# A change to a kernel

A Trainium2 kernel in Tile. Each change is traced through the code before it is run; then its result is given, and at the end why.

## The inputs

The reference program's inputs, by name, type and shape:

~~~text
x: float32 [16, 112, 256]
ctx_1024: float32 [16, 375, 256]
mask_BxS2_bf1: bool [16, 375]
mask_1x1xSxS2_ik1: int32 [1, 1, 112, 375]
g_xattn: float32 [4]
g_ffn: float32 [4]
L0_xattn_wq: float32 [256, 256]
L0_xattn_bq: float32 [256]
L0_xattn_wk: float32 [256, 256]
L0_xattn_bk: float32 [256]
L0_xattn_wv: float32 [256, 256]
L0_xattn_bv: float32 [256]
L0_xattn_ln_g: float32 [256]
L0_xattn_ln_b: float32 [256]
L0_xattn_kan_base_w: float32 [256, 256]
L0_xattn_kan_spline_w: float32 [256, 256, 8]
L0_xattn_kan_spline_scaler: float32 [256, 256]
L0_ffn_Wq: float32 [256, 256]
L0_ffn_routers: float32 [255, 256]
L0_ffn_leaf_keys: float32 [256, 256]
L0_ffn_leaf_values: float32 [256, 256]
L0_ffn_Wout_w: float32 [256, 256]
L0_ffn_Wout_b: float32 [256]
L1_xattn_Wq: float32 [1024, 256]
L1_xattn_Wkv: float32 [2048, 256]
L1_xattn_Wout: float32 [256, 1024]
L1_xattn_b_out: float32 [256]
L1_ffn_w1: float32 [8, 256, 128]
L1_ffn_b1: float32 [8, 128]
L1_ffn_w2: float32 [8, 128, 256]
L1_ffn_b2: float32 [8, 256]
L1_ffn_centroids: float32 [8, 256]
L1_ffn_w_route: float32 [8, 256]
L2_xattn_Wq: float32 [256, 256]
L2_xattn_bq: float32 [256]
L2_xattn_Wk: float32 [256, 256]
L2_xattn_bk: float32 [256]
L2_xattn_Wv: float32 [256, 256]
L2_xattn_bv: float32 [256]
L2_xattn_Wo: float32 [256, 256]
L2_xattn_bo: float32 [256]
L2_ffn_ln_w: float32 [256]
L2_ffn_Wg: float32 [256, 8]
L2_ffn_bg: float32 [8]
L2_ffn_W1a: float32 [8, 256, 1024]
L2_ffn_b1a: float32 [8, 1024]
L2_ffn_W1b: float32 [8, 256, 1024]
L2_ffn_b1b: float32 [8, 1024]
L2_ffn_W2: float32 [8, 1024, 256]
L2_ffn_b2: float32 [8, 256]
L3_xattn_Wq: float32 [256, 256]
L3_xattn_bq: float32 [256]
L3_xattn_Wk: float32 [256, 256]
L3_xattn_bk: float32 [256]
L3_xattn_Wv: float32 [256, 256]
L3_xattn_bv: float32 [256]
L3_xattn_Wo: float32 [256, 256]
L3_xattn_bo: float32 [256]
L3_ffn_w1: float32 [8, 704, 256]
L3_ffn_w2: float32 [8, 256, 704]
L3_ffn_w3: float32 [8, 704, 256]
L3_ffn_new_w1: float32 [1, 704, 256]
L3_ffn_new_w2: float32 [1, 256, 704]
L3_ffn_new_w3: float32 [1, 704, 256]
L3_ffn_gate_weight: float32 [8, 256]
L3_ffn_new_gate_weight: float32 [1, 256]
L3_ffn_gate_bias: float32 [1]
~~~

## The kernel

This version passes the check below. Parts that the changes do not touch are left out, as marked.

~~~python
from contextlib import ExitStack
import numpy as np
import concourse.bacc as bacc
import concourse.bass as bass
import concourse.tile as tile
from concourse import mybir
from concourse._compat import with_exitstack
from concourse.bass_utils import run_bass_kernel_spmd
from concourse.masks import make_identity, make_upper_triangular
F32 = mybir.dt.float32
U8 = mybir.dt.uint8
BF16 = mybir.dt.bfloat16
# ... lines 13 to 15 left out
AX = mybir.AxisListType
PSUM = bass.MemoryType.PSUM
P = 128
NB, S, KV, D = 16, 112, 375, 256
KC = 125
T = NB * S
NT = T // P
HT = NT // 2
GT = 4 * S
LN_EPS = 1e-5
MASKED = 2.0 ** 50
FMAX = 3.4028234663852886e38
FEPS = 1.1920928955078125e-07
E1, E2, E3 = 8, 8, 9
# ... lines 30 to 38 stand in the diff
    at = 0
    for name, n in [
        ("bq0", 2), ("bk0", 2), ("lng", 2), ("lnb", 2), ("b1", 8),
        ("bqA", 4), ("bqB", 4), ("bkC", 4), ("lnw", 2), ("b1a", 64), ("b1b", 64),
        ("bqP", 4), ("bk3", 2), ("wroute", 16), ("wg", 16), ("wgate", 18),
    ]:
        _COLS[name] = (at, n)
        at += n
    return at
NCOL = _col_layout()
_ROWS = {}
def _row_layout():
    at = 0
    for name, n in [
# ... lines 53 to 60 left out
C_CEN = 744
NCON = 752
@with_exitstack
def flamingo_kernel(ctx, tc, a, out):
    nc = tc.nc
    const = ctx.enter_context(tc.tile_pool(name="const", bufs=1))
    wpool = ctx.enter_context(tc.tile_pool(name="wpool", bufs=6))
# ... lines 68 to 71 left out
    def banks(tag):
        return tc.tile_pool(name=f"{tag}ps", bufs=2, space=PSUM)
    def wslot(name):
        return wpool.tile([P, 2048], F32, tag="w", name=name)
    def load_w(name, src=None):
        t = wslot(name)
        src = a[name] if src is None else src
# ... lines 79 to 89 left out
    x = const.tile([P, NT, D], F32, name="x")
# ... lines 91 to 93 left out
    rows = const.tile([P, NROW], F32, name="rows")
    nc.scalar.dma_start(rows, a["rows"].partition_broadcast(P))
    cols = const.tile([P, NCOL], F32, name="cols")
# ... lines 97 to 99 left out
    con = const.tile([P, NCON], F32, name="con")
    nc.sync.dma_start(con, a["con"])
    e_rows = const.tile([8, 3, D], F32, name="e_rows")
    nc.sync.dma_start(e_rows, a["e_rows"])
    hT = const.tile([P, 2, T], F32, name="hT")
    ident = const.tile([P, P], F32, name="ident")
    make_identity(nc, ident)
    ident_b = const.tile([P, P], BF16, name="ident_b")
    nc.vector.tensor_copy(ident_b, ident)
    def col(name, i=0):
        at, n = _COLS[name]
        return cols[:, at + i:at + i + 1]
    def cmat(name, k, n):
        at, _ = _COLS[name]
        return cols[:, at + k * n:at + (k + 1) * n]
    def row(name, parts=P):
        at, n = _ROWS[name]
        return rows[:parts, at:at + n]
    b2x = const.tile([P, 2, 2], F32, name="b2x")
# ... lines 119 to 127 left out
    mvs = const.tile([P, NT, 2], F32, name="mvs")
    rss = const.tile([P, NT], F32, name="rss")
    gt = const.tile([P, 8], F32, name="gt")
# ... lines 131 to 139 left out
    def inv_sqrt_parts(dst, src, eps, op=ALU.add, pin=free, up=None):
        v = lnp.tile(list(src.shape), F32, tag=f"v{src.shape[1]}", name="v", bufs=2)
        t = lnp.tile(list(src.shape), F32, tag=f"t{src.shape[1]}", name="t", bufs=2)
        def guess():
            if up is None:
# ... lines 145 to 178 left out
    def scaled(n, pin=free, keep=None):
        h = lnp.tile([P, D], F32, tag="h", name=f"h{n}") if keep is None else keep[:, n, :]
        pin(nc.vector.tensor_scalar(
            h, x[:, n, :], mvs[:, n, 0:1], rss[:, n:n + 1], ALU.subtract, ALU.mult
        ))
        return h
    def norm_rows(n, bank, tr=None, act=True, scale_by=None, keep=None, h=None):
        pin = tc.keep_in_program_order if tr else free
        if h is None:
            h = scaled(n, pin, keep)
        tp = bank(f"tp{n}")
        if len(tp.shape) == 2:
            tp = tp[:, :D].rearrange("p (c t) -> p c t", c=2)
        for c in range(2):
            (tr or nc.tensor.transpose)(tp[:, c, :], h[:, c * P:(c + 1) * P], ident)
        if scale_by is not None:
            for c in range(2):
                nc.scalar.activation(
                    hT[:, c, n * P:(n + 1) * P], tp[:, c, :], AF.Identity,
                    scale=col(scale_by, c),
                )
            return
        dst, src = hT[:, :, n * P:(n + 1) * P], tp
# ... lines 202 to 206 left out
    def mm2(dst, lhs, rhs, mm=None):
        for k in range(2):
            (mm or nc.tensor.matmul)(dst, lhs(k), rhs(k), start=(k == 0), stop=(k == 1))
    def spin(dst, n, src=None, mm=None):
        for _ in range(n):
            (mm or nc.tensor.matmul)(
                dst, ident, rows[:, :dst.shape[1]] if src is None else src, start=True, stop=True
            )
    def gated_add(pool, n, ps, g, bias):
        src = ps
        if bias is not None:
            t = pool.tile([P, D], F32, tag="oadd", name=f"oadd{n}", bufs=2)
            nc.vector.tensor_tensor(t, ps, bias, ALU.add)
# ... lines 220 to 222 left out
    def context(pool, tag, b, bufs=2):
# ... lines 224 to 275 left out
    def gated_biases(pool, gates, which):
        gT = pool.tile([8, T], F32, tag="gT", name="gT", bufs=1)
        def turn(n0):
            m = min(4, NT - n0)
            tp = ps_mm(f"gtp{n0}")
            for i in range(m):
                nc.tensor.transpose(tp[:8, i * P:(i + 1) * P], gates[:, n0 + i, :], ident)
            nc.scalar.copy(gT[:, n0 * P:(n0 + m) * P], tp[:8, :m * P])
# ... lines 284 to 291 left out
    def attention8(pool, pp, tag, hd, nu, qb, wq, wk, wv, q_out, k_out, unit_done,
# ... lines 293 to 310 left out
        def kv_tasks(w):
# ... lines 312 to 322 left out
            def v_part(i, act):
                if i == 0:
                    made["v", w] = pool.tile([KC, 3, W], F32, tag="v", name=f"{tag}v{w}", bufs=3)
                ps = bank(f"vps{w}_{i}")
                both(ps[:KC, :W], lambda k: made["cb", b][:, k, i * KC:(i + 1) * KC],
                     lambda k: wv(k, un))
                copy(made["v", w][:, i, :], ps[:KC, :W], act)
            return [lambda act, c=c: k_part(c, act) for c in range(nc_)] + [
                lambda act, i=i: v_part(i, act) for i in range(3)]
        def q_tasks(G):
            n = qb * S
            def q_part(c, act):
# ... lines 335 to 338 left out
                ps = bank(f"qps{G}_{c}")
# ... lines 340 to 345 left out
        def scores(w, half):
            b, un = divmod(w, nu)
            if mask_of is not None and un == 0 and half == 0:
# ... lines 349 to 352 left out
            pe = pool.tile([S, 4, KV], F32, tag="pe", name=f"{tag}pe{w}_{half}", bufs=2)
            made["pe", w, half] = pe
            for p in range(2):
                sc = pp.tile([P, 2, 512], F32, tag="sc", name=f"{tag}sc{w}_{half}{p}", bufs=2)
# ... lines 357 to 361 left out
            for p in range(2):
                sc = made["sc", p]
                mx = pool.tile([S, 2], F32, tag="mx", name=f"{tag}mx{w}_{half}{p}", bufs=3)
                made["mx", p] = mx
                if mask_of is None:
                    pin(nc.vector.tensor_reduce(mx, sc[:S, :, :KV], AX.X, ALU.max, negate=True))
# ... lines 368 to 373 left out
        def exponentials(w, half, p):
            pe, sc, mx = made["pe", w, half], made["sc", p], made["mx", p]
            sums = made["sums", w][:, 4 * half + 2 * p:4 * half + 2 * p + 2]
            for j in range(2):
                e = pe[:, 2 * p + j, :]
                pin(nc.scalar.activation(
                    e, sc[:S, j, :KV] if mask_of is None else e, AF.Exp, bias=mx[:, j:j + 1],
                    scale=1.0 if mask_of is None else -1.0, accum_out=sums[:, j:j + 1],
# ... lines 382 to 389 left out
        def by_keys(w, half, p):
            pe = made["pe", w, half]
            if p == 0:
                made["pT", w, half] = pool.tile(
                    [KC, 4, 3 * S], F32, tag="pT", name=f"{tag}pT{w}_{half}", bufs=2
                )
            pT = made["pT", w, half]
            for h in (2 * p, 2 * p + 1):
                tp = bank(f"tp{w}_{half}{h}")
                for i in range(3):
                    tr(tp[:KC, i * S:(i + 1) * S], pe[:, h, i * KC:(i + 1) * KC], ident[:S, :S])
                copy(pT[:, h, :], tp[:KC, :3 * S], h in by_act)
# ... lines 402 to 419 left out
        for t in (first(bank, tr) if first else []) + q_tasks(0):
# ... lines 421 to 423 left out
        steps = [(w, half) for w in range(units) for half in range(2)]
        group = nu * qb
        for s in range(len(steps) + 1):
            if s < len(steps):
                w, half = steps[s]
# ... lines 429 to 440 left out
            if s < len(steps) and steps[s][1] == 0:
                n = (n + 1) // 2
            todo, late = late[:n], late[n:]
            now = steps[s] if s < len(steps) else None
            for p in range(2):
                if s >= 1:
                    by_keys(*steps[s - 1], p)
# ... lines 448 to 461 left out
            if calm:
                calm.pop(0)()
            if s >= 1:
                late += values(*steps[s - 1])
        for t in late:
            t(False)
    def to_slots(dst, src, second=nc.sync):
        for h in range(8):
            p0 = 32 * (h % 4)
            pin = free if second is nc.sync else pinned
            pin((second if h % 2 else nc.sync).dma_start(dst[p0:p0 + 16, h // 4::2, :], src[16 * h:16 * h + 16, :, :]))
    half_on = [(r // 16) * 16 + (r + 8) % 16 for r in range(32)]
    def rotary_parts(pool, tag, dst, src, cos, sin, sign, pin=free):
# ... lines 475 to 485 left out
    def kv_store(tag):
        k = dram.tile([NB, P, 2, KV], F32, name=f"{tag}ks")
        v = dram.tile([NB, KC, 3, 512], F32, name=f"{tag}vs")
# ... lines 489 to 491 left out
    NB3 = 6
    def keys_and_values3(pool, tag, batches, ahead=0):
        wkv = pool.tile([P, 1024], F32, name=f"{tag}w", bufs=1)
        nc.sync.dma_start(wkv, a["w_l3"][:, 1024:])
        wk, wv = (w3(wkv, i * 512, D) for i in range(2))
        at = _COLS["bk3"][0]
        return keys_and_values(
            pool, tag, lambda k, c: wk[:, k, c * P:(c + 1) * P], lambda k: wv[:, k, :],
            cols[:, at:at + 2], store_kv3, batches, ahead,
        )
    def fill(n=1):
        for _ in range(n):
            if filler:
# ... lines 505 to 511 stand in the diff
        store_queue = nc.scalar if ahead else nc.sync
        cbs = [context(pool, tag, b, ahead) for b in batches] if ahead else []
        def k_part(b, c):
            if c == 0:
                held["cb"] = cbs.pop(0) if ahead else context(pool, tag, b, 3)
                held["kc"] = pool.tile([P, 2, KV], F32, tag="kc", name=f"{tag}kc{b}", bufs=2)
            if fill_pairs:
                if c == 0:
                    held["kp"] = ps_pair(f"{tag}kps{b}")
                ps = held["kp"][:, c, :]
            else:
                ps = ps_pt(f"{tag}kps{b}_{c}")
            kc = held["kc"]
            mm2(ps[:, :KV], lambda k: wk(k, c), lambda k: held["cb"][:, k, :])
            nc.scalar.activation(kc[:, c, :], ps[:, :KV], AF.Identity, bias=bk[:, c:c + 1])
            if c == 1:
                store_queue.dma_start(ks[b], kc)
        def v_part(b, i0, n):
            if fill_pairs:
                if i0 == 0:
                    held["vp"] = ps_pair(f"{tag}vps{b}")
                ps = held["vp"][:, i0 // 2, :]
            else:
                ps = (ps_o if n == 2 else ps_mm)(f"{tag}vps{b}_{i0}")
# ... lines 536 to 542 stand in the diff
            )
            if i0:
                store_queue.dma_start(vs[b], vt.rearrange("p i h e -> p i (h e)"))
        todo = []
        for b in batches:
            todo += [lambda b=b: k_part(b, 0), lambda b=b: k_part(b, 1),
                     lambda b=b: v_part(b, 0, 2), lambda b=b: v_part(b, 2, 1)]
        return todo
    empty = const.tile([P, D], F32, name="empty")
    nc.vector.memset(empty, 0.0)
    def query_slots(pool, tag):
        return pool.tile([P, 4, T], F32, name=f"{tag}qT", bufs=1)
    def zero_slots(qT, G):
        pinned(nc.vector.memset(qT[:, :, G * GT:(G + 1) * GT], 0.0))
    def k_tiles(pool, tag):
        return [pool.tile([P, 4, KV], F32, name=f"{tag}kT{i}", bufs=1) for i in range(3)]
    def v_tiles(pool, tag):
        return [pool.tile([KC, 3, 512], F32, name=f"{tag}v{i}", bufs=1) for i in range(3)]
# ... lines 561 to 569 left out
    def query_group(pool, tag, qT, wq, q_out, G, ps=None, mm=None, later=None):
        qc = pool.tile([P, 2, GT], F32, tag="qc", name=f"{tag}qc{G}", bufs=2)
        if ps is None:
            ps = ps_pair(f"{tag}qps{G}")
        for c in range(2):
            mm2(ps[:, c, :GT], lambda k: wq(k, c), lambda k: hT[:, k, G * GT:(G + 1) * GT], mm)
# ... lines 576 to 578 left out
        if later is None:
# ... lines 580 to 583 left out
    def moments_at(*at):
        return lambda *_: moments(*at, pinned)
    def roots_at(*at):
        return lambda *_: roots(*at, pinned)
    hs = {}
    def scaled_at(n):
        return lambda *_: hs.update({n + i: scaled(n + i, pinned) for i in range(2)})
    def rows_at(n, m=2, scale_by=None):
        def task(room, three, mm, tr):
            ps = room()
            for i in range(m):
                norm_rows(n + i, lambda _: ps[:, 2 * i:2 * i + 2, :], tr, scale_by=scale_by,
                          h=hs.pop(n + i))
        return task
    both = const.tile([P, NT, 16], F32, name="both")
    class Outcome:
        def __init__(self, wo, g, rms, scale_by, w, E, bias, store, with_x):
            self.wo, self.g, self.rms, self.scale_by = wo, g, rms, scale_by
            self.w, self.E, self.bias, self.store, self.with_x = w, E, bias, store, with_x
        def add(self, n, ps, mm=None, pin=free):
            for i in range(2):
                for c in range(2):
                    mm2(ps[:, 2 * i + c, :], lambda k: hT[:, k, (n + i) * P:(n + i + 1) * P],
# ... lines 607 to 614 left out
        def route(self, n, ps, mm=None, pin=free):
# ... lines 616 to 622 left out
            pin(nc.vector.tensor_tensor(
                both[:, n:n + 2, :E], ps[:, :32].rearrange("p (i e) -> p i e", i=2)[:, :, :E],
                self.bias.unsqueeze(1).to_broadcast([P, 2, E]), ALU.add,
            ))
        def tasks(self, at, to, behind, bias):
            for n, at_n in zip(range(0, NT - 2, 2), at):
# ... lines 629 to 631 left out
                todo = [bias[n // 2], moments_at(n, 1), moments_at(n + 1, 1)]
                todo += [lambda n=n, i=i: self.part(n, i, pinned) for i in range(4)]
                todo += [lambda n=n + i: self.scale(n, pinned) for i in range(2)]
                for i, t in enumerate(todo):
                    s = add_at + 1 + min(i, 7)
                    behind.setdefault(min(s, 64 + i // 3), []).append(t)
                for i, s in enumerate(rows):
                    m = 2 // len(rows)
                    to.setdefault(s, []).append(rows_at(n + i, m, self.scale_by))
# ... lines 641 to 646 left out
        def rest(self, tag, bias):
# ... lines 648 to 650 left out
            bias[n // 2]()
            moments(n, 2)
            roots(n, 2, rms=self.rms)
            for i in range(n, n + 2):
                self.scale(i)
                norm_rows(i, ps_pt, scale_by=self.scale_by, h=hs.pop(i))
            self.route(n, ps_o(f"{tag}r"))
    def attention16(pool, pp, tag, qT, kTs, vs_, store, nm=None, maskT=None, tasks=({}, {}, {}), spins=(0, 0)):
        units = 4 * NB
        between, amid, behind = tasks
# ... lines 661 to 669 left out
        tiles = {}
# ... lines 671 to 676 left out
        def scores(u):
# ... lines 678 to 686 left out
            if nm is None:
                pinned(nc.vector.tensor_reduce(mx[:, :, 16], sc[:S, :, :KV], AX.X, ALU.min))
            else:
                for j in range(4):
                    ms = pool.tile([S, KV], F32, tag="ms", name=f"{tag}ms{u}_{j}", bufs=2)
# ... lines 692 to 696 left out
        def queries_above(u):
            b, gr = divmod(u, 4)
            qa = pool.tile([P, S], F32, tag="qa", name=f"{tag}qa{u}", bufs=3)
            nc.vector.tensor_tensor(
                qa, mi[:, M_MX:M_MX + S], qT[:, gr, cols_of(b)], ALU.subtract
            )
            tiles["qa", u] = qa
        def by_keys(r):
# ... lines 705 to 707 left out
            if maskT is not None:
                for i in range(n):
                    mm(st[:KC, i, :3 * S], ident_b[:KC, :KC], maskT, start=True, stop=False)
            for c in range(3):
                for i, h in enumerate(heads):
                    kT, qa, p0 = kTs[h // 16 % 3], tiles["qa", h // 4], 32 * (h % 4)
                    mm(st[:KC, i, c * S:(c + 1) * S],
                       kT[p0:p0 + 32, h // 4 % 4, c * KC:(c + 1) * KC], qa[p0:p0 + 32, :],
                       start=maskT is None, stop=maskT is None or c == 2)
            pT = pool.tile([KC, 3, 3 * S], F32, tag="pT", name=f"{tag}pT{r}", bufs=4)
            nc.scalar.activation(pT[:, :n, :], st[:KC, :n, :3 * S], AF.Exp)
# ... lines 719 to 732 left out
        def normalise(u):
# ... lines 734 to 739 left out
            nc.vector.tensor_tensor(
                o.rearrange("p (h e) -> p h e", h=4), p3[:, :, :16],
                sums.unsqueeze(2).to_broadcast([S, 4, 16]), ALU.mult,
# ... lines 743 to 755 left out
        for s in range(units + 6):
# ... lines 757 to 759 left out
            def three():
                return pp.tile([P, 3, 512], F32, tag="sT", name=f"{tag}bt{s}_{len(tiles)}", bufs=1)
            def free_bank():
                if "free" not in tiles:
                    tiles["free"] = pp.tile([P, 4, 512], F32, tag="sS", name=f"{tag}fr", bufs=1)
                    tiles["next"] = 0
                tiles["next"] += 1
                return tiles["free"][:, tiles["next"] % 4, :].rearrange("p (c t) -> p c t", c=4)
# ... lines 768 to 799 left out
            for t in behind.get(s, ()):
# ... lines 801 to 807 left out
    def outcome_bias(pool, tag, wo, bv_at, bias, g):
        bvc = pool.tile([P, 2], F32, name=f"{tag}bvc", bufs=1)
        nc.sync.dma_start(bvc, a["rows"][bv_at:bv_at + D].rearrange("(c p) -> p c", p=P))
        ps = ps_mm(f"{tag}bias")
        mm2(ps[:, :D], lambda k: bvc[:, k:k + 1].to_broadcast([P, P]), lambda k: wo[:, k, :])
        brow = pool.tile([P, D], F32, name=f"{tag}brow", bufs=1)
        nc.vector.tensor_tensor(brow, ps[:, :D], row(bias), ALU.add)
        nc.vector.tensor_scalar(brow, brow, g, None, ALU.mult)
        def add(n0):
            m = min(2, NT - n0)
            xs = x[:, n0:n0 + m, :]
            pinned(nc.vector.tensor_tensor(
                xs, xs, brow.unsqueeze(1).to_broadcast([P, m, D]), ALU.add
            ))
        return [lambda n0=n0: add(n0) for n0 in range(0, NT, 2)]
    ones_b = const.tile([P, P], BF16, name="ones_b")
    nc.vector.memset(ones_b, 1.0)
    tri_b = const.tile([P, P], BF16, name="tri_b")
    make_upper_triangular(nc, tri_b, 1.0, diag=False)
    token_no = const.tile([P, NT], F32, name="token_no")
    nc.gpsimd.iota(
        token_no, [[P, NT]], base=0, channel_multiplier=1, allow_small_or_imprecise_dtypes=True,
    )
    less_T = const.tile([P, NT], F32, name="less_T")
    nc.vector.tensor_scalar(less_T, token_no, float(T), None, ALU.subtract)
    count = const.tile([P, P], F32, name="count")
    nc.gpsimd.iota(
        count, [[1, P]], base=0, channel_multiplier=0, allow_small_or_imprecise_dtypes=True,
    )
    down = const.tile([P, E3], F32, name="down")
    nc.vector.tensor_scalar(down, count[:, :E3], -1.0, float(E3), ALU.mult, ALU.add)
# ... lines 839 to 846 stand in the diff
        nc.gpsimd.dma_start(rs[T:, :], empty)
# ... lines 848 to 855 stand in the diff
        nc.vector.tensor_copy(sel.rearrange("p e n -> p n e"), two)
        sel2 = sel.rearrange("p e n -> p (e n)")
        what = small([P, 2, 2 * NT], "what")
        prod = small([P, 2, NT, n_e], "prod")
        nc.vector.tensor_tensor(
            prod, one, gates.unsqueeze(1).to_broadcast([P, 2, NT, n_e]), ALU.mult
        )
        nc.vector.tensor_reduce(
            what[:, 1, :].rearrange("p (k n) -> p k n", k=2), prod, AX.X, ALU.add
        )
        cp, tp = ps_pt(f"{tag}cp"), ps_pt(f"{tag}tp")
        w = n_e * NT
        nc.tensor.matmul(cp[:, :w], tri_b, sel2, start=True, stop=True)
        nc.tensor.matmul(tp[:, :w], ones_b, sel2, start=True, stop=True)
        tot = small([P, n_e, NT], "tot")
        nc.scalar.copy(tot.rearrange("p e n -> p (e n)"), tp[:, :w])
        if not filler:
            spin(ps_o(f"{tag}spin")[:, :w], 30, tot.rearrange("p e n -> p (e n)"))
        upto = small([P, n_e, NT], "upto")
        nc.vector.tensor_tensor_scan(
# ... lines 876 to 904 stand in the diff
            ALU.mult,
        )
        nc.vector.tensor_reduce(pos, prod, AX.X, ALU.add)
        posi, lo_i, hi_i = (small([P, 2, NT], n, I32) for n in ("posi", "lo_i", "hi_i"))
        lo, hi = small([P, 2, NT], "lo"), small([P, 2, NT], "hi")
        nc.vector.tensor_copy(posi, pos)
        nc.vector.tensor_scalar(hi_i, posi, 7, None, ALU.logical_shift_right)
        nc.vector.tensor_copy(hi, hi_i)
        nc.vector.scalar_tensor_tensor(lo, hi, -float(P), pos, ALU.mult, ALU.add)
        at_hi = small([P, 2 * NT, nt], "at_hi")
        nc.vector.tensor_tensor(
            at_hi, hi.rearrange("p k n -> p (k n)").unsqueeze(2).to_broadcast([P, 2 * NT, nt]),
            count[:, :nt].unsqueeze(1).to_broadcast([P, 2 * NT, nt]), ALU.is_equal,
        )
        nc.vector.scalar_tensor_tensor(
            what[:, 0, :].rearrange("p (k n) -> p k n", k=2), lo, -1.0,
            less_T.unsqueeze(1).to_broadcast([P, 2, NT]), ALU.mult, ALU.add,
        )
        val = small([P, 2 * NT, 2, nt], "val")
        nc.vector.tensor_tensor(
            val, at_hi.unsqueeze(2).to_broadcast([P, 2 * NT, 2, nt]),
            what.rearrange("p j t -> p t j").unsqueeze(3).to_broadcast([P, 2 * NT, 2, nt]),
            ALU.mult,
        )
        at_lo = small([P, 2 * NT, P], "at_lo")
        for k in range(2):
            nc.vector.tensor_tensor(
                at_lo[:, k * NT:(k + 1) * NT, :], lo[:, k, :].unsqueeze(2).to_broadcast([P, NT, P]),
                count.unsqueeze(1).to_broadcast([P, NT, P]), ALU.is_equal,
            )
        ps = ps_mm(f"{tag}slot")
        for i in range(2 * NT):
            nc.tensor.matmul(
                ps[:, :2 * nt], at_lo[:, i, :], val[:, i].rearrange("p j s -> p (j s)"),
                start=(i == 0), stop=(i == 2 * NT - 1),
            )
        if filler:
            fill(len(filler))
# ... lines 943 to 957 stand in the diff
        )
        gs = small([P, nt], "gslot", F32, keep)
        nc.scalar.copy(gs, ps[:, nt:2 * nt])
        return ei, tok, gs
    def expert_blocks(
        pool, keep, tag, n_e, weights, chunks, biased, ei, tok, gs, dst, scale_by=None, hooks=None,
# ... lines 964 to 1049 stand in the diff
    with tc.tile_pool(name="yT", bufs=1) as yTp:
        yT = yTp.tile([P, 2, T], F32, name="yT")
        wq, wk, wv, wbase = (w3(w_l0, i * 512, D) for i in range(4))
        with tc.tile_pool(name="l0x", bufs=2) as pool:
            bqv = pool.tile([P, 2], F32, name="bqv", bufs=1)
            at = _ROWS["bv0"][0]
            nc.scalar.dma_start(bqv, a["rows"][at:at + D].rearrange("(c p) -> p c", p=P))
            nc.vector.tensor_tensor(
                bqv, bqv, cols[:, _COLS["bq0"][0]:_COLS["bq0"][0] + 2], ALU.add
            )
            res = {}
            ends = {0: 3, 4: 7, 8: 11, 12: 14, 15: 15}
            y = pool.tile([S, NB, D], F32, name="y", bufs=1)
            ready, calm, made0 = [], [], []
            ymv = pool.tile([S, NB, 2], F32, name="ymv", bufs=1)
            yrs = pool.tile([S, NB], F32, name="yrs", bufs=1)
            def q_out0(dst, ps, c, G, act):
                if c == 0:
                    res[G] = pool.tile([P, 2, GT], F32, tag="res", name=f"res{G}", bufs=2)
                tc.keep_in_program_order(
                    nc.scalar.activation(res[G][:, c, :], ps, AF.Identity, bias=bqv[:, c:c + 1])
                )
                return nc.vector.tensor_scalar(
                    dst, ps, col("bq0", c), 1.0 / 16.0, ALU.add, ALU.mult
                )
            def k_out0(dst, ps, c, act):
                if act:
                    return nc.scalar.activation(dst, ps, AF.Identity, bias=col("bk0", c))
                return nc.vector.tensor_scalar(dst, ps, col("bk0", c), None, ALU.add)
            def unit_done0(b, un, po, sums, bank, mm, tr):
# ... lines 1080 to 1083 left out
                def by_queries(act):
# ... lines 1085 to 1091 left out
                    pin(nc.vector.tensor_tensor(
                        y[:, b, :].rearrange("p (h e) -> p h e", h=8),
                        ps[:S, :D].rearrange("p (h e) -> p h e", h=8),
                        sums.unsqueeze(2).to_broadcast([S, 8, 32]), ALU.mult,
# ... lines 1096 to 1098 left out
                    for f, last in ends.items():
                        if last == b:
# ... lines 1101 to 1112 left out
            def rows_of_y(b0, b1):
                for b in range(b0, b1):
                    tc.keep_in_program_order(nc.vector.tensor_scalar(
                        y[:, b, :], y[:, b, :], ymv[:, b, 0:1], yrs[:, b:b + 1],
                        ALU.subtract, ALU.mult,
                    ))
                    ready.append(lambda act, b=b: turned_y(b))
            def turned_y(b):
                bank, tr = made0
                tp = bank(f"ytp{b}")
                for c in range(2):
                    tr(tp[:, c * S:(c + 1) * S], y[:, b, c * P:(c + 1) * P], ident[:S, :S])
                for c in range(2):
                    tc.keep_in_program_order(nc.vector.tensor_scalar(
                        yT[:, c, b * S:(b + 1) * S], tp[:, c * S:(c + 1) * S],
                        col("lng", c), col("lnb", c), ALU.mult, ALU.add,
# ... lines 1129 to 1131 left out
            behind = [(4, 5, 6), (7, 8), (9, 10), (11, 12), (13,)]
            def norm0(w, bank, tr):
                some = range(4) if w < 0 else behind[w] if w < len(behind) else ()
                return [lambda act, n=n: norm_rows(n, bank, tr, act=n < 4) for n in some]
            with tc.tile_pool(name="a0ps", bufs=1, space=PSUM) as pp:
                attention8(
# ... lines 1138 to 1140 left out
                    first=lambda bank, tr: norm0(-1, bank, tr), extra=norm0, calm=calm,
# ... lines 1142 to 1149 left out
        for c in range(2):
            sp3 = w_sp[c].rearrange("p (j o) -> p j o", j=8)
            scl = w_scl[:, c * D:(c + 1) * D].unsqueeze(1).to_broadcast([P, 8, D])
# ... lines 1153 to 1168 left out
        with tc.tile_pool(name="kan", bufs=2) as pool:
            two_col = pool.tile([P, 1], F32, name="two_col", bufs=1)
            nc.vector.memset(two_col, 2.0)
            for t0 in range(0, T, 256):
                acc = ps_pair(f"kan{t0}")
                yb = yT[:, :, t0:t0 + 256]
                def add_terms(src, w, first, last):
                    for i in range(2):
                        for c in range(2):
                            nc.tensor.matmul(
                                acc[:, i, :D], src[:, c, i * P:(i + 1) * P], w(c),
                                start=(first and c == 0), stop=(last and c == 1),
                            )
                sl = pool.tile([P, 2, 256], F32, tag="silu", name=f"silu{t0}")
                nc.scalar.activation(sl, yb, AF.Silu)
                add_terms(sl, lambda c: wbase[:, c, :], True, False)
                for j in range(8):
                    u = pool.tile([P, 512], F32, tag="u", name=f"u{t0}_{j}", bufs=3)
                    nc.scalar.activation(
                        u.rearrange("p (c t) -> p c t", c=2), yb, AF.Abs,
                        bias=con[:, C_CEN + j:C_CEN + j + 1], scale=2.5,
                    )
                    ab = pool.tile([P, 2, 512], F32, tag="ab", name=f"ab{t0}_{j}", bufs=3)
                    nc.vector.tensor_scalar(ab[:, 1, :], u, -1.0, 0.0, ALU.add, ALU.min)
                    nc.scalar.activation(ab[:, 0, :], u, AF.Relu, bias=two_col, scale=-1.0)
                    sq = pool.tile([P, 2, 512], F32, tag="sq", name=f"sq{t0}_{j}", bufs=2)
                    nc.scalar.activation(sq, ab, AF.Square)
                    nc.vector.tensor_tensor(ab, ab, sq, ALU.mult)
                    sp = pool.tile([P, 2, 256], F32, tag="sp", name=f"sp{t0}_{j}", bufs=3)
                    nc.vector.scalar_tensor_tensor(
                        sp.rearrange("p c t -> p (c t)"), ab[:, 1, :], 4.0, ab[:, 0, :],
# ... lines 1200 to 1207 left out
    all3 = {
        n: dram.tile([E3, *a["new_" + n].shape], F32, name=f"all_{n}") for n in ("w1", "w3", "w2")
# ... lines 1210 to 1219 left out
    with tc.tile_pool(name="l0f", bufs=1) as pool:
        for half in range(2):
# ... lines 1222 to 1224 left out
            for s0 in range(0, HT * P, GT):
                for c in range(2):
                    ps = ps_mm(f"fqp{half}_{s0}_{c}")
                    at = half * HT * P + s0
                    mm2(ps[:, :GT], lambda k: wq[:, k, c * P:(c + 1) * P],
# ... lines 1230 to 1256 left out
            for c in range(2):
                for n0 in range(0, HT, 4):
                    m = min(4, HT - n0)
                    tp = ps_pt(f"ltp{half}_{c}_{n0}")
# ... lines 1261 to 1290 left out
    for k in range(2):
        tp = ps_mm(f"ctp{k}")
# ... lines 1293 to 1301 left out
    with tc.tile_pool(name="l1x", bufs=2) as pool, tc.tile_pool(
        name="a1ps", bufs=1, space=PSUM
    ) as pp:
# ... lines 1305 to 1320 left out
        def key_rotations(pool):
# ... lines 1322 to 1328 left out
            held = {}
            def start(b, c):
                held[b, c] = pool.tile([P, KV], F32, tag="kraw", name=f"kraw{b}_{c}", bufs=3)
                nc.gpsimd.dma_start(held[b, c], store_kv2[0][b, :, c, :])
            def turn(b, c):
                k = held[b, c]
                for part in rotary_parts(
                        pool, f"k{b}_{c}", k, k, tabs[:, 0, :], tabs[:, 1, :], 1.0, pinned):
                    part()
                nc.gpsimd.dma_start(kr_store[b, :, c, :], k)
            todo, halves = [], [(b, c) for b in range(NB) for c in range(2)]
            for h in halves[:2]:
                start(*h)
            for i, h in enumerate(halves):
                ahead = halves[i + 2:i + 3]
# ... lines 1344 to 1352 left out
        oT1, added, turned = {}, [], []
# ... lines 1354 to 1388 left out
    w2 = load_w("w_l1e2").rearrange("p (e n) -> p e n", e=E1)
# ... lines 1390 to 1425 left out
    with tc.tile_pool(name="l1f", bufs=2) as pool:
# ... lines 1427 to 1440 left out
        for e, t0, tn in [(e, *b) for e in range(late) for b in BLOCKS] + [
# ... lines 1442 to 1444 left out
            hid = pool.tile([P, 512], F32, tag="hid", name=f"e1d{e}_{t0}", bufs=3)
# ... lines 1446 to 1473 left out
    with tc.tile_pool(name="l2x", bufs=2) as pool:
# ... lines 1475 to 1491 left out
        amid, behind = {10: [rows_at(8)], 13: [rows_at(10)], 16: [rows_at(12)]}, later_tiles()
# ... lines 1493 to 1496 left out
        with tc.tile_pool(name="a2ps", bufs=1, space=PSUM) as pp:
# ... lines 1498 to 1506 left out
    with tc.tile_pool(name="l2k", bufs=1) as keep:
        with tc.tile_pool(name="l2r", bufs=2) as pool:
# ... lines 1509 to 1512 left out
            ei, tok, gs = dispatch(pool, keep, "d2", one, two, gates, E2)
# ... lines 1514 to 1533 left out
        some = q_at.tile([P, S], F32, name="some", bufs=1)
# ... lines 1535 to 1557 left out
        def weights2(e, b):
# ... lines 1559 to 1563 left out
            bias = biases.tile([P, 2, 1, 8], F32, tag="bias", name=f"bias2_{b}")
            nc.sync.dma_start(bias, b_src[:, :, bass.ds(e, 1), :])
            wa, wb = (t.rearrange("p (k n) -> p k n", k=2) for t in ts[:2])
            w2_ = ts[2].rearrange("p (f n) -> p f n", f=8)
            return wa, wb, w2_, lambda j, f: bias[:, j, 0, f:f + 1]
        with tc.tile_pool(name="l2f", bufs=2) as pool:
# ... lines 1570 to 1592 left out
    with tc.tile_pool(name="l3x", bufs=2) as pool:
# ... lines 1594 to 1621 left out
        behind = {s: [scaled_at(n)] for s, n in ((1, 4), (2, 6), (5, 8), (7, 10), (10, 12))}
# ... lines 1623 to 1626 left out
        with tc.tile_pool(name="a3ps", bufs=1, space=PSUM) as pp:
# ... lines 1628 to 1634 left out
    with tc.tile_pool(name="l3k", bufs=1) as keep:
        with tc.tile_pool(name="l3r", bufs=2) as pool:
# ... lines 1637 to 1647 left out
            ei, tok, gs = dispatch(pool, keep, "d3", one, two, sg, E3)
# ... lines 1649 to 1659 left out
        with tc.tile_pool(name="l3f", bufs=2) as pool:
# ... lines 1661 to 1689 left out
    for at, n in ((C_M8, 8), (C_M9, 9)):
# ... lines 1691 to 1786 left out
~~~

## The check

Each version is built for the chip and then run in the instruction-level simulator with its race detector on. The run must end, and the outputs must be finite and agree with the reference within bounds. A version can fail by a data race, a semaphore race, a deadlock, NaN or inf, wrong values, a read of memory that it has not written, or a refusal by the build. The simulator fills memory that was never written with NaN and refuses most reads of bytes that still belong to an earlier tile. Tile gives a tile its slot at its first write; tiles of one tag take their slots in the order in which the code first writes them, while other ready work may be reordered; a deadlock over slots is found when the kernel is built.

## Change 1, to the kernel above

~~~diff
--- before.py
+++ after.py
@@ -30,9 +30,10 @@
 F2 = 1024
 HID = 704
 BK = 256
-def _n_blocks(n_e):
-    return (2 * T - n_e) // BK + n_e
-SURE = 18
+WHOLE = 13
+HALVES = 6
+def _most_halves(n_e):
+    return max(n_e, (2 * T - n_e) // P + n_e - 2 * WHOLE)
 NH3 = 6
 _COLS = {}
 def _col_layout():
@@ -505,7 +506,8 @@
                 filler.pop(0)()
     def keys_and_values(pool, tag, wk, wv, bk, store, batches, ahead=0):
         ks, vs = store
-        vts = [pool.tile([KC, 3, 16, 32], F32, name=f"{tag}v{i}", bufs=1) for i in range(2)]
+        vts = [pool.tile([KC, 3, 16, 32], F32, name=f"{tag}v{i}", bufs=1)
+               for i in range(4 if ahead else 2)]
         for t in vts:
             nc.gpsimd.memset(t, 1.0)
         held = {}
@@ -536,7 +538,7 @@
             for i in range(n):
                 mm2(ps[:KC, i * D:(i + 1) * D],
                     lambda k: held["cb"][:, k, (i0 + i) * KC:(i0 + i + 1) * KC], wv)
-            vt = vts[b % 2]
+            vt = vts[b % len(vts)]
             nc.scalar.copy(
                 vt[:, i0:i0 + n, :, :16],
                 ps[:KC, :n * D].rearrange("p (i h e) -> p i h e", i=n, h=16),
@@ -839,8 +841,11 @@
     run = const.tile([P, E3, NT], F32, name="run")
     nc.vector.memset(run, 1.0)
     nc.vector.memset(run[:, :, 0:1], 0.0)
-    steps = const.tile([P, T // BK], F32, name="steps")
-    nc.vector.tensor_scalar(steps, count[:, :T // BK], float(BK), None, ALU.mult)
+    steps = const.tile([P, 2, T // BK], F32, name="steps")
+    for i in range(2):
+        nc.vector.tensor_scalar(
+            steps[:, i, :], count[:, :T // BK], float(BK), float(i * P), ALU.mult, ALU.add
+        )
     def row_store(tag):
         rs = dram.tile([T + P, D], F32, name=f"{tag}rows")
         acc = dram.tile([T + P, D], F32, name=f"{tag}acc")
@@ -848,8 +853,9 @@
         return rs, acc
     store2, store3 = row_store("s2"), row_store("s3")
     def dispatch(pool, keep, tag, one, two, gates, n_e):
-        nb = _n_blocks(n_e)
-        nt = nb * BK // P
+        nh = _most_halves(n_e)
+        nb = WHOLE + nh
+        nt = 2 * WHOLE + nh
         def small(shape, name, dt=F32, pool=pool):
             return pool.tile(shape, dt, tag=name, name=f"{tag}{name}", bufs=1)
         sel = small([P, n_e, NT], "sel", BF16)
@@ -876,29 +882,49 @@
             upto.rearrange("p e n -> p (e n)"), run.rearrange("p e n -> p (e n)")[:, :w],
             tot.rearrange("p e n -> p (e n)"), 0.0, ALU.mult, ALU.add,
         )
-        over = small([P, n_e, 7], "over")
+        over = small([P, 2, n_e, 7], "over")
         nc.vector.tensor_tensor(
-            over, upto[:, :, NT - 1:NT].to_broadcast([P, n_e, 7]),
-            steps.unsqueeze(1).to_broadcast([P, n_e, 7]), ALU.is_gt,
-        )
-        blocks = small([P, n_e], "blocks")
-        nc.vector.tensor_reduce(blocks, over, AX.X, ALU.add)
-        ends = small([P, n_e], "ends")
-        nc.vector.tensor_tensor_scan(
-            ends, run[:, 0, 1:2].to_broadcast([P, n_e]), blocks, 0.0,
-            ALU.mult, ALU.add,
-        )
-        begins = small([P, n_e], "begins")
-        nc.vector.tensor_tensor(begins, ends, blocks, ALU.subtract)
+            over, upto[:, :, NT - 1:NT].unsqueeze(1).to_broadcast([P, 2, n_e, 7]),
+            steps.unsqueeze(2).to_broadcast([P, 2, n_e, 7]), ALU.is_gt,
+        )
+        each = small([P, 2, n_e], "each")
+        nc.vector.tensor_reduce(each, over, AX.X, ALU.add)
+        pairs = each[:, 1, :]
+        always = run[:, 0, 1:2].to_broadcast([P, n_e])
+        ends, kept, begins = (small([P, n_e], n) for n in ("ends", "kept", "begins"))
+        nc.vector.tensor_tensor_scan(ends, always, pairs, 0.0, ALU.mult, ALU.add)
+        nc.vector.tensor_tensor(begins, ends, pairs, ALU.subtract)
+        nc.vector.tensor_scalar(begins, begins, float(WHOLE), None, ALU.min)
+        nc.vector.tensor_scalar(ends, ends, float(WHOLE), None, ALU.min)
+        nc.vector.tensor_tensor(kept, ends, begins, ALU.subtract)
+        halves, hends = small([P, n_e], "halves"), small([P, n_e], "hends")
+        nc.vector.tensor_reduce(
+            halves, each.rearrange("p i e -> p e i"), AX.X, ALU.add
+        )
+        nc.vector.scalar_tensor_tensor(halves, kept, -2.0, halves, ALU.mult, ALU.add)
+        nc.vector.tensor_tensor_scan(hends, always, halves, 0.0, ALU.mult, ALU.add)
+        first, shift = small([P, n_e], "first"), small([P, n_e], "shift")
+        nc.vector.tensor_scalar(first, kept, float(BK), None, ALU.mult)
+        nc.vector.tensor_tensor(shift, hends, halves, ALU.subtract)
+        nc.vector.scalar_tensor_tensor(shift, ends, -2.0, shift, ALU.mult, ALU.add)
+        nc.vector.tensor_scalar(shift, shift, float(P), float(WHOLE * BK), ALU.mult, ALU.add)
         nc.vector.tensor_tensor(upto, upto, tot, ALU.subtract)
+        nc.vector.tensor_tensor(
+            upto.rearrange("p e n -> p (e n)"), cp[:, :w], upto.rearrange("p e n -> p (e n)"),
+            ALU.add,
+        )
+        behind = small([P, n_e, NT], "behind")
+        nc.vector.tensor_tensor(
+            behind, upto, first.unsqueeze(2).to_broadcast([P, n_e, NT]), ALU.is_ge
+        )
+        nc.vector.tensor_tensor(
+            behind, behind, shift.unsqueeze(2).to_broadcast([P, n_e, NT]), ALU.mult
+        )
         nc.vector.scalar_tensor_tensor(
             upto, begins.unsqueeze(2).to_broadcast([P, n_e, NT]), float(BK), upto,
             ALU.mult, ALU.add,
         )
-        nc.vector.tensor_tensor(
-            upto.rearrange("p e n -> p (e n)"), cp[:, :w], upto.rearrange("p e n -> p (e n)"),
-            ALU.add,
-        )
+        nc.vector.tensor_tensor(upto, upto, behind, ALU.add)
         pos = small([P, 2, NT], "pos")
         nc.vector.tensor_tensor(
             prod, one, upto.rearrange("p e n -> p n e").unsqueeze(1).to_broadcast([P, 2, NT, n_e]),
@@ -943,15 +969,16 @@
         else:
             spin(ps_o(f"{tag}spin2")[:, :P], 14, at_lo[:, 0, :])
         which = small([P, nb, n_e], "which")
-        nc.vector.tensor_tensor(
-            which, ends.unsqueeze(1).to_broadcast([P, nb, n_e]),
-            count[:, :nb].unsqueeze(2).to_broadcast([P, nb, n_e]), ALU.is_le,
-        )
+        for last, b0, n in ((ends, 0, WHOLE), (hends, WHOLE, nh)):
+            nc.vector.tensor_tensor(
+                which[:, b0:b0 + n, :], last.unsqueeze(1).to_broadcast([P, n, n_e]),
+                count[:, :n].unsqueeze(2).to_broadcast([P, n, n_e]), ALU.is_le,
+            )
         ef = small([P, nb], "ef")
         nc.vector.tensor_reduce(ef, which, AX.X, ALU.add)
         ei = small([P, nb + 1], "ei", I32, keep)
         nc.vector.tensor_scalar(ei[:, :nb], ef, float(n_e - 1), None, ALU.min)
-        nc.vector.tensor_copy(ei[:, nb:], ends[:, n_e - 1:])
+        nc.vector.tensor_copy(ei[:, nb:], hends[:, n_e - 1:])
         tok = small([P, nt], "tok", I32, keep)
         nc.vector.tensor_scalar(
             tok, ps[:, :nt], token_no[:, 0:1], float(T), ALU.add, ALU.add
@@ -964,86 +991,103 @@
     ):
         rs, acc = dst
         nf = len(chunks)
-        def block(b):
+        held, turned = {}, {}
+        def fetch(b):
             e = nc.values_load(
                 ei[0:1, b:b + 1], engines=[mybir.EngineType.SP], min_val=0, max_val=n_e - 1,
                 skip_runtime_bounds_check_because="clamped to n_e - 1; a count is not negative",
             )
-            wa, wb, w2, bias = weights(e, b)
+            held[b] = weights(e, b)
+        def turn(b):
+            m = 2 if b < WHOLE else 1
+            K, at0 = m * P, b * m + (0 if m == 2 else WHOLE)
             xb = keep.tile([P, 2, D], F32, tag="xb", name=f"{tag}xb{b}", bufs=3)
-            for i in range(2):
-                at = 2 * b + i
+            for i in range(m):
+                at = at0 + i
                 nc.gpsimd.indirect_dma_start(
                     xb[:, i, :], None, rs,
                     bass.IndirectOffsetOnAxis(ap=tok[:, at:at + 1], axis=0),
                 )
             tp = ps_pt(f"{tag}xt{b}")
             for c in range(2):
-                for i in range(2):
+                for i in range(m):
                     nc.tensor.transpose(
-                        tp[:, c * BK + i * P:c * BK + (i + 1) * P],
+                        tp[:, c * K + i * P:c * K + (i + 1) * P],
                         xb[:, i, c * P:(c + 1) * P], ident,
                     )
             xT = pool.tile([P, 2, BK], F32, tag="xT", name=f"{tag}xT{b}", bufs=2)
             for c in range(2):
-                src = tp[:, c * BK:(c + 1) * BK]
+                src = tp[:, c * K:(c + 1) * K]
                 if scale_by is None:
-                    nc.vector.tensor_copy(xT[:, c, :], src)
+                    nc.vector.tensor_copy(xT[:, c, :K], src)
                 else:
-                    nc.vector.tensor_scalar(xT[:, c, :], src, col(scale_by, c), None, ALU.mult)
+                    nc.vector.tensor_scalar(xT[:, c, :K], src, col(scale_by, c), None, ALU.mult)
+            turned[b] = m, K, at0, xT
+        def block(b, then=None):
+            wa, wb, w2, bias = held.pop(b)
+            m, K, at0, xT = turned.pop(b)
             hid = pool.tile([P, nf, BK], F32, tag="hid", name=f"{tag}hid{b}", bufs=2)
             for f2 in range(0, nf, 2):
                 ab = ps_pair(f"{tag}ab{b}_{f2}")
                 for f in range(f2, min(f2 + 2, nf)):
                     f0, fn = chunks[f]
                     for j, w in ((0, wa), (1, wb)):
-                        mm2(ab[:fn, f - f2, j * BK:(j + 1) * BK], lambda k: w[:, k, f0:f0 + fn],
-                            lambda k: xT[:, k, :])
+                        mm2(ab[:fn, f - f2, j * K:(j + 1) * K], lambda k: w[:, k, f0:f0 + fn],
+                            lambda k: xT[:, k, :K])
                 for f in range(f2, min(f2 + 2, nf)):
                     fn = chunks[f][1]
-                    pa, pb = (ab[:fn, f - f2, j * BK:(j + 1) * BK] for j in range(2))
-                    s = pool.tile([P, BK], F32, tag="gs", name=f"{tag}gs{b}_{f}", bufs=3)
+                    pa, pb = (ab[:fn, f - f2, j * K:(j + 1) * K] for j in range(2))
+                    s = pool.tile([P, BK], F32, tag="gs", name=f"{tag}gs{b}_{f}", bufs=3)[:fn, :K]
                     if biased:
-                        nc.scalar.activation(s[:fn], pa, AF.Silu, bias=bias(0, f))
+                        nc.scalar.activation(s, pa, AF.Silu, bias=bias(0, f))
                         nc.vector.scalar_tensor_tensor(
-                            hid[:fn, f, :], pb, bias(1, f), s[:fn], ALU.add, ALU.mult
+                            hid[:fn, f, :K], pb, bias(1, f), s, ALU.add, ALU.mult
                         )
                     else:
-                        nc.scalar.activation(s[:fn], pa, AF.Silu)
-                        nc.vector.tensor_tensor(hid[:fn, f, :], pb, s[:fn], ALU.mult)
+                        nc.scalar.activation(s, pa, AF.Silu)
+                        nc.vector.tensor_tensor(hid[:fn, f, :K], pb, s, ALU.mult)
+            if then is not None:
+                turn(then)
             y = pool.tile([P, 2, D], F32, tag="y", name=f"{tag}y{b}", bufs=2)
             po = ps_pt(f"{tag}yo{b}")
-            for i in range(2):
+            for i in range(m):
                 for f, (f0, fn) in enumerate(chunks):
                     nc.tensor.matmul(
                         po[:, i * D:(i + 1) * D], hid[:fn, f, i * P:(i + 1) * P], w2[:fn, f, :],
                         start=(f == 0), stop=(f == nf - 1),
                     )
-                at = 2 * b + i
+                at = at0 + i
                 nc.vector.tensor_scalar(
                     y[:, i, :], po[:, i * D:(i + 1) * D], gs[:, at:at + 1], None, ALU.mult
                 )
             for t in (hooks or {}).get(b, ()):
                 t()
-            for i in range(2):
-                at = 2 * b + i
+            for i in range(m):
+                at = at0 + i
                 nc.gpsimd.indirect_dma_start(
                     acc, bass.IndirectOffsetOnAxis(ap=tok[:, at:at + 1], axis=0),
                     y[:, i, :], None, compute_op=ALU.add,
                 )
-        nb = _n_blocks(n_e)
-        for b in range(SURE):
-            block(b)
+        nh = _most_halves(n_e)
+        fetch(0)
+        turn(0)
+        for b in range(WHOLE + HALVES):
+            block(b, b + 1)
+            fetch(b + 1)
         used = nc.values_load(
-            ei[0:1, nb:nb + 1], min_val=0, max_val=nb,
-            skip_runtime_bounds_check_because="a count of blocks",
-        )
-        with tc.If(used > SURE):
-            for b in range(SURE, SURE + 2):
-                block(b)
-            with tc.If(used > SURE + 2):
-                for b in range(SURE + 2, nb):
-                    block(b)
+            ei[0:1, WHOLE + nh:WHOLE + nh + 1], min_val=0, max_val=nh,
+            skip_runtime_bounds_check_because="a count of half blocks",
+        )
+        def more(h):
+            if h < nh:
+                with tc.If(used > h):
+                    fetch(WHOLE + h)
+                    turn(WHOLE + h)
+                    block(WHOLE + h)
+                    more(h + 1)
+        with tc.If(used > HALVES):
+            block(WHOLE + HALVES)
+        more(HALVES + 1)
     BLOCKS = [(0, 512), (512, 512), (1024, 512), (1536, 256)]
     def w3(t, at, n):
         return t[:, at:at + 2 * n].rearrange("p (k n) -> p k n", k=2)
~~~

### Trace

1. The diff, hunk by hunk.
 - Constants: `_n_blocks` and `SURE` go; `WHOLE = 13`, `HALVES = 6` and `_most_halves` come.
 - `keys_and_values`: `vts` holds 4 tiles when `ahead` is nonzero, else 2; the index becomes `b % len(vts)`.
 - `steps` becomes [P, 2, 7].
 - `dispatch`: `nb`, `nt`, `over`, `each`, `ends`, `kept`, `begins`, `halves`, `hends`, `first`, `shift`, `behind`; the `cp` add moves up; `which` is filled in two parts; `ei[:, nb:]` takes `hends`.
 - `expert_blocks`: split into `fetch`, `turn` and `block`; tags xb, xT, hid, gs, y; PSUM from `ps_pt` and `ps_pair`; new nesting of `tc.If`.

2. Constants. T = 1792, so 2T = 3584. For n_e = 8: 3576 // 128 = 27, and 27 + 8 - 26 = 9, so nh = 9, nb = 22, nt = 35. For n_e = 9: 3575 // 128 = 27, giving nh = 10, nb = 23, nt = 36. The old nt values were 42 and 44, so `at_hi` and `val` shrink and `ps[:, :2 * nt]` is 72 columns at most. `count` has 128 columns, enough for every slice.

3. Does the larger `vts` break the ones lanes or the space? Every tile in `vts` gets `nc.gpsimd.memset(t, 1.0)`, and the copy writes only `[..., :16]`. Batch b writes `vt[:, 0:2]` and then `vt[:, 2:3]` before the store; both calls pick the same tile since b is the same. Batches four apart share a tile, and the later copy must follow the earlier store, a dependency that Tile tracks on the tile. Each tile is 3*512*4 = 6144 bytes per partition, so the `ahead` pool grows by 12288 bytes. The callers that set `ahead` and their pool contents are left out, so no total can be formed; this stays a small open risk.

4. `steps`: row 0 is 0, 256, ..., 1536 and row 1 is 128, 384, ..., 1664. `count` is written by the iota before it, and both rows are filled. `over` broadcasts [P, 1, n_e, 1] against [P, 2, 1, 7], three free dims, as many as `prod` has.

5. Do the counts come out right? For an expert count c, `each[:, 0]` is ceil(c/256) and `each[:, 1]` is the number of j with c > 256j + 128. With c = 300: 2 and 1, sum 3 = ceil(300/128). With c = 128: 1 and 0. With c = 1792: 7 and 7, sum 14. So the sum is the number of 128-row pieces and row 1 is its half rounded down. The reduce over `"p i e -> p e i"` adds the two rows along the innermost dim, and its output is [P, n_e].

6. The clamp: `ends` is scanned, `begins` is taken as `ends - pairs` before either is clamped, then both go to at most 13, and `kept` is the difference. With pairs 6, 5, 4: ends 6, 11, 15, begins 0, 6, 11; clamped ends 6, 11, 13; kept 6, 5, 2. The third expert's other two pairs become four halves through `halves = sum - 2*kept`.
 The total of halves: if pairs sum to less than 13, it is the number of odd experts, at most n_e. Otherwise it is the piece total less 26, and pieces are at most 27 + n_e. Both are bounded by nh, so `max_val=nh` holds.

7. Positions. `upto` is read by `over` at its last column before `upto - tot`. Then `cp` is added, making `upto` the exclusive index of a token within its expert. One input of that add is PSUM, one SBUF, which VectorE accepts (the Trainium skill's PSUM page permits one PSUM tensor input).
 For an index at least `kept*256`, the sum is begins*256 + idx + 3328 + 128*(hbegin - 2*ends). As ends = begins + kept, this is 3328 + 128*hbegin + (idx - 256*kept), exactly the half region. The compare uses `upto` before begins is added, so it compares the bare index. Is the order of the in-place add safe? `behind` is written before the `scalar_tensor_tensor` on `upto` in program order, and Tile orders the later write behind that read. Unselected tokens get finite values that `one` multiplies by zero.

8. Every new small tile has a writer before its first reader: `each` before `pairs`, `hends` before `shift`, `first` before `behind`. `always` reads `run[:, 0, 1:2]`, which stays 1.0, since only column 0 is zeroed.

9. `which`: columns 0 to 12 compare `ends`, columns 13 on compare `hends` with `count` from 0. All nb columns are covered because 13 + nh = nb. The number of ends at or below the block number is the expert owning it, also past experts with zero kept. `ei` at column nb holds the number of halves, and the load reads `WHOLE + nh`, the same column.

10. Indices in the blocks. b = 0: m = 2, at0 = 0. b = 12: at 24, 25. b = 13: m = 1, K = 128, at0 = 26. The last for n_e = 9 is b = 22: at 35, inside nt = 36. Row 3328 >> 7 = 26 agrees. Unused slots decode to row T + p, distinct per partition, and `rs[T:]` is zeroed, so the gather reads written rows; duplicates within one scatter, against which the DMA page of the Trainium skill warns, do not arise from padding.

11. Are half-written tiles read past their written part? For m = 1, `xb[:, 0]` is filled and only i = 0 is transposed; `tp` columns 0 to 255 are written and read; `xT[:, c, :128]`, `hid[:fn, f, :128]` and `s` sliced `[:fn, :K]` match their readers. `po` and `y` use i = 0 alone, and the scatter reads `y[:, 0, :]`. In `ab` the two j groups occupy 0 to 127 and 128 to 255 of a bank, each finished before the next start; clearing bits leaves data in place. This closes.

12. The new pipelining. `fetch(0)`, `turn(0)`; then block(0) consumes, `turn(1)` runs between its ab matmuls and `po`, and `fetch(1)` follows. Does it need a slot that cannot free? xT(1) takes the second of two slots and xT(0) has no later reader. `tp(1)` is evacuated by VectorE copies depending only on the transposes, so `po(0)` can take a `ps_pt` slot in turn. Weights of b are last read in block(b), before fetch(b+1) in program order, so one set of three wide slots is needed, of six. No cycle forms. Gathers read `rs`, scatters touch `acc`, so the earlier gather meets no scatter.

13. The tail. At b = 18 `turn(19)` and `fetch(19)` run. `tc.If(used > 6)` holds block(19), which is half 6. Then `more(7)` nests blocks 20, 21 and, for nine experts, 22, each with its own fetch and turn. Half h is processed exactly when used > h. `more(h)` stops at nh, and as each of its blocks has its own fetch and turn, `held` and `turned` are never missing a key.
 Does reading tiles filled outside the branch hurt when it is skipped? The weights and xT of block 19 are written unconditionally, with in-range `ei[19]` and `tok`; when skipped they are just unread. Their release depends on accessors inside the branch, as tok and gs, allocated outside, were already read inside a branch. Tile generates these waits.

14. Hooks are keyed by block number and the dictionaries are left out, as are the layer 3 weights. Blocks 0 to 18 run unconditionally, more than the former 0 to 17, so a key that was unconditional stays so.

15. Forecast. No fault follows from the printed lines. The riskiest new access is block(19) reading `held[19]` and `turned[19]` inside `tc.If`; the unconditional `turn(19)` and `fetch(19)` at b = 18 close it. The remaining doubt is the 12 KiB in the `ahead` pool and the handling of branch-crossing tiles. The version is expected to pass.

Verdict before the run: it passes the check (chance of passing: 77 in 100).

### Result

The version passed the check. It also gave the right result on a Trainium2 chip.

## Why change 1 passed

A near version deadlocked:

~~~text
DeadlockException: Deadlock detected!
Tile wa2_20_17682 (needed by I-17678, BassTileConditionalBlock from kernel.py::1083) is waiting for a slot of tag 'w' of pool 'wpool' (bufs=6); only 3 of that tag's slots are held (by wa2_19_17587, wb2_19_17589, wc2_19_17591), but this control-flow block can't start until as many are free as its body uses.
If the tiles on a line above must be live at the same time, raise bufs= for their tag or give some of them another tag.
  line 1826, in kernel: with tile.TileContext(nc) as tc:
~~~

From that version to this one:

~~~diff
--- before.py
+++ after.py
@@ -1082,10 +1082,11 @@
             if h < nh:
                 with tc.If(used > h):
-                    if h > HALVES:
-                        fetch(WHOLE + h)
-                        turn(WHOLE + h)
+                    fetch(WHOLE + h)
+                    turn(WHOLE + h)
                     block(WHOLE + h)
                     more(h + 1)
-        more(HALVES)
+        with tc.If(used > HALVES):
+            block(WHOLE + HALVES)
+        more(HALVES + 1)
     BLOCKS = [(0, 512), (512, 512), (1024, 512), (1536, 256)]
     def w3(t, at, n):
~~~

The riskiest place is the tail: `fetch(19)` runs unconditionally at b = 18, yet its weights are consumed only inside a branch. The rule comes from the message: a control-flow block "can't start until as many are free as its body uses".

In the near version `more(HALVES)` put `block(19)` in the same outermost `If` as the nested fetches of 20 and 21 (nh = 9 for eight experts). The printed code gives each fetch three tiles, as `wa2_19`, `wb2_19` and `wc2_19` show. The body therefore likely counted six slots of `w`. Only three of `bufs=6` were free. The three held are read by `block(19)`, in the same outermost `If` as the block that was waiting, and were not released before that block had to start. Tile found this while building, so nothing reached a chip.

Here `with tc.If(used > HALVES): block(WHOLE + HALVES)` is a branch of its own and fetches nothing. It reads `held` and `turned` and ends. Then `more(HALVES + 1)` starts with block 19's weights released and up to six slots to claim. The runtime result is unaffected, since `used > 7` implies `used > 6`. For nine experts, `more(7)` holds blocks 20 to 22; the layer 3 weights are left out, so their slot use is not printed. The passing build and the correct chip run show that it fits.

The trace in hindsight. Step 13 decided it but closed the wrong risk: it checked that block 19 has writers and said "Tile generates these waits". It never asked how many slots a branch needs before it starts. Step 12's "No cycle forms" examined the unrolled loop only.

Step 13 is false in "Half h is processed exactly when used > h": halves 0 to 5 run unconditionally, as blocks 13 to 18; only halves 6 and up depend on `used`.

Steps 3, 12 and 14 rest on left-out lines: the `ahead` pool's contents, the `ps_pt` buffers and the hook dictionaries. The pass settles the 12288-byte growth and the branch-crossing tiles.

To carry over. When tiles are prefetched outside a `tc.If` and consumed inside it, count the slots of that tag that each branch nested in it or after it uses for its own tiles, and check that as many are free as its body uses, or that the tiles held outside can be released before that branch starts.
